# A change to a kernel

A Trainium2 kernel in raw Bass. Each change is traced through the code before it is run; then its result is given, and at the end why.

## The inputs

From the reference program:

~~~python
kernel_name = 'mk_seq_postln_d1_jaxref_r4_88f30e'
~~~

The reference program's inputs, by name, type and shape:

~~~text
L0_attn_x: float32 [16, 512, 256]
L0_attn_qkv_w: float32 [768, 256]
L0_attn_proj_w: float32 [256, 256]
L0_attn_proj_b: float32 [256]
L0_attn_slopes: float32 [16]
L0_ffn_routing_W: float32 [8, 256]
L0_ffn_expert_bias: float32 [8]
L0_ffn_sW1: float32 [256, 128]
L0_ffn_sb1: float32 [128]
L0_ffn_sW2: float32 [128, 256]
L0_ffn_sb2: float32 [256]
L0_ffn_rW1: float32 [8, 256, 128]
L0_ffn_rb1: float32 [8, 128]
L0_ffn_rW2: float32 [8, 128, 256]
L0_ffn_rb2: float32 [8, 256]
~~~

## The kernel

This version passes the check below. Parts that the changes do not touch are left out, as marked.

~~~python
from contextlib import ExitStack
import numpy as np
import concourse.bass as bass
from concourse import mybir
ALU = mybir.AluOpType
ACT = mybir.ActivationFunctionType
F32 = mybir.dt.float32
BF16 = mybir.dt.bfloat16
F16 = mybir.dt.float16
F32R = mybir.dt.float32r
AX = mybir.AxisListType.X
NB, T, C = 16, 512, 256
H, D = 16, 16
E = 8
# ... lines 15 to 44 stand in the diff
def bank_uses():
# ... lines 46 to 52 stand in the diff
def build(nc, A, out):
    with ExitStack() as ctx:
        _build(nc, ctx, A, out)
def _build(nc, ctx, A, out):
    def sb(name, shape, dt=F32):
        return ctx.enter_context(nc.sbuf_tensor(name, shape, dt))
    def ps(name, shape, dt=F32):
        return ctx.enter_context(nc.psum_tensor(name, shape, dt))
    def dr(name, shape, dt):
# ... lines 62 to 69 stand in the diff
    wqkv = sb("wqkv", [128, 2, 768])
    wp = sb("wp", [128, 4, C])
    w1 = [sb(f"w1_{i}", [128, 9, 2, 128]) for i in range(2)]
    w2 = sb("w2", [128, 9, C])
    rw = sb("rw", [128, 2, 32])
    b1 = sb("b1", [128, 9])
    ebb = sb("ebb", [128, 4, E])
    sb2 = sb("sb2", [128, C])
    rb2 = sb("rb2", [E, C])
# ... lines 79 to 96 stand in the diff
    sc = sb("sc", [128, 2, 16])
    scr = sb("scr", [128, 2, 16])
    z = sb("z", [128, 4, C])
    x1 = [sb(f"x1_{i}", [128, 4, C]) for i in range(2)]
    x1T = [sb(f"x1T_{i}", [128, 2, T]) for i in range(2)]
# ... lines 102 to 110 left out
    th = sb("th", [128, T])
    cf = sb("cf", [128, 2, T])
    zb = sb("zb", [128, T])
    hs = [sb(f"hs{i}", [128, T]) for i in range(2)]
    pS = [ps(f"pS{i}", [128, T]) for i in range(2)]
    pT = [ps(f"pT{i}", [128, T]) for i in range(2)]
# ... lines 117 to 142 stand in the diff
    s_th, s_a, s_hs, s_z2, s_o = (sem(n) for n in ("s_th", "s_a", "s_hs", "s_z2", "s_o"))
    G = bank_uses()
    SETS = 5
    def R(i):
        return rr[:, i, :, :]
    def RB(i):
        return rm[:, i, :].rearrange("p (t a) -> p t a", a=1).broadcast_to([128, 4, E])
# ... lines 150 to 165 stand in the diff
            e.dma_start(xT[:, :, :], A["xT"].rearrange("(c p) n -> p c n", p=128)[:, :, b * T:(b + 1) * T]
                        ).then_inc(l_xT, 16)
        def load_x(b):
            if b:
                e.wait_ge(s_x1, b)
            e.dma_start(z[:, :, :], A["x"][b].rearrange("(t p) c -> p t c", p=128)).then_inc(l_x, 16)
        def parts_out(b, i):
            half_, side = divmod(i, 2)
            hs_ = slice(half_ * 8, half_ * 8 + 8)
# ... lines 175 to 203 stand in the diff
            e.dma_start(d_sum[g % 2][:, :], pvs[16:128:32, g % SETS, :]).then_inc(sum_w[g % 2], 16)
        def sums_in(g):
# ... lines 206 to 212 left out
        def rec_rows(g):
            e.wait_ge(rec_w[g % 2], 16 * (g // 2 + 1))
            if g > 1:
                e.wait_ge(s_att, g - 1)
# ... lines 217 to 219 left out
        def comb_out(b):
            e.wait_ge(g_free, full("comb", 0, b))
            e.dma_start(d_comb, cT[:, :]).then_inc(comb_w, 16)
# ... lines 223 to 229 stand in the diff
        load_xT(0)
        e.dma_start(rope[:, 0, :], A["k_cos"]).then_inc(l_rope, 16)
        e.dma_start(rope[:, 1, :], A["k_sin"]).then_inc(l_rope, 16)
        e.dma_start(idf[:, :], A["k_idf"]).then_inc(l_id, 16)
        load_x(0)
        e.dma_start(wp[:, :, :], A["wp"]).then_inc(l_w, 16)
        for t_, e_ in stage:
            e.dma_start(t_.rearrange("p (e c n) -> p e c n", c=2, n=128), A["w1"][:, e_]).then_inc(l_w, 16)
        e.dma_start(w2[:, :, :], A["w2"]).then_inc(l_w, 16)
        e.dma_start(rw[:, :, :], A["rwT"]).then_inc(l_w, 16)
        e.dma_start(b1[:, :], A["b1"]).then_inc(l_w, 16)
        e.dma_start(sb2[:, :], A["sb2"].rearrange("(a c) -> a c", a=1).broadcast_to([128, C])).then_inc(l_w, 16)
        for t in range(4):
            e.dma_start(ebb[:, t, :], A["eb"].rearrange("(a c) -> a c", a=1).broadcast_to([128, E])).then_inc(l_w, 16)
# ... lines 244 to 252 stand in the diff
            if s > 16 and s % 16 == 3 and s <= NT + 3:
                m_rows_in((s - 3) // 16 - 1)
# ... lines 255 to 261 left out
                if (b := due(s, EVAC + 8 + 16 * g)) >= 0:
                    rec_rows(4 * b + g)
# ... lines 264 to 273 stand in the diff
                    assemble(2 * b + i)
            if (b := due(s, XT_LOAD)) > 0:
                load_xT(b)
            if (b := due(s, NORM1 + 1 - 64)) > 0:
                load_x(b)
            if (b := due(s, NORM2 + 1)) >= 0:
                e.wait_ge(s_o, b + 1)
                e.dma_start(out[b].rearrange("(t p) c -> p t c", p=128), x1[b % 2][:, :, :]).then_inc(out_w, 16)
# ... lines 282 to 310 stand in the diff
            e.wait_ge(s_exp, 4 * w + 4)
            e.wait_ge(g_free, full("v", 1, b))
            if kt == 0 and g > 0:
                e.wait_ge(s_ev, g)
            for hh in range(4):
                h = (g % 4) * 4 + hh
                last = e.matmul(pV[32 * hh:32 * hh + 32, :], vv[b % 2][:, kt, h, :], ee[:, w % 3, hh, :],
                                start=(kt == 0), stop=(kt == 3))
            last.then_inc(s_pv, 1)
# ... lines 320 to 352 stand in the diff
            if b == 0:
                e.wait_ge(l_id, 16)
            for t in range(4):
                last = e.transpose(pG[:, t * 128:t * 128 + 128], x1[b % 2][:, t, c * 128:c * 128 + 128], idf[:, :])
            last.then_inc(g_full, 1)
        def route(b):
            bank("route", 0, b)
            e.wait_ge(g_free, full("turn", 1, b))
            for n in range(4):
                for t in range(4):
                    last = e.matmul(pG[32 * t:32 * t + 32, 0:128], rw[:, n // 2, :],
                                    x1T[n % 2][:, n // 2, t * 128:t * 128 + 128], start=(n == 0), stop=(n == 3))
            last.then_inc(g_full, 1)
        def logits(b):
            bank("logits", 0, b)
            e.transpose(pG[:, 0:128], lgT[:, :], idf[:, :]).then_inc(g_full, 1)
        def comb(b):
            bank("comb", 0, b)
            e.wait_ge(s_comb, b + 1)
# ... lines 372 to 425 stand in the diff
            if (b := due(s, ROUTE)) >= 0:
                route(b)
            if (b := due(s, ROUTE + 1)) >= 0:
                logits(b)
# ... lines 430 to 437 stand in the diff
        def link(ins):
            nonlocal links
            links += 1
            ins.then_inc(s_link, 1)
# ... lines 442 to 456 stand in the diff
            e.transpose(mT[:, i, :], mp[:, i, :, :, :].rearrange("p h a t -> p (h a t)")).then_inc(s_mT, 1)
        def reciprocals(g):
# ... lines 459 to 461 left out
            e.reciprocal(scr[:, g % 2, :], sc[:, g % 2, :]).then_inc(s_rec, 1)
        def scale_att(g):
            e.wait_ge(rec_in[g % 2], 64 * (g // 2 + 1))
            e.tensor_tensor(pvs[:, g % SETS, :], pvs[:, g % SETS, :], rb[:, g % 2, :], ALU.mult).then_inc(s_att, 1)
        def shuffle(b, i):
            e.wait_ge(g_free, full("qk", i, b))
            if 4 * b + i:
                e.wait_ge(s_part, 4 * b + i)
            e.stream_shuffle(sh[:, :], raw[:, :], SWAP).then_inc(s_sh, 1)
        def rotate(i):
            e.wait_ge(s_sh, i + 1)
            if i == 0:
                e.wait_ge(l_rope, 32)
            link(e.tensor_tensor(raw[:, :], raw[:, :], rope[:, 0, :], ALU.mult))
# ... lines 476 to 489 stand in the diff
            e.wait_ge(g_full, full("proj", j, b))
            e.tensor_tensor(zz, pG[:, :], zz, ALU.add).then_inc(g_free, 1)
            e.wait_ge(g_free, full("proj", j, b))
# ... lines 493 to 500 left out
        def norm1(b):
# ... lines 502 to 506 left out
            for t in range(4):
                last = e.tensor_scalar(x1[b % 2][:, t, :], z[:, t, :], mv[:, 0, t, 0:1], rs[:, 0, t:t + 1],
# ... lines 509 to 544 left out
        def top(b, n):
            src = (7, 11)[n]
# ... lines 547 to 559 left out
            linked()
            if n == 0:
                link(e.scalar_tensor_tensor(R(11), R(8), -1e30, R(7), ALU.mult, ALU.add))
# ... lines 563 to 583 stand in the diff
            e.wait_ge(s_x1b, b + 1)
            e.tensor_tensor(xx, pD[j][:, :, :].rearrange("p t c -> p (t c)"), xx, ALU.add).then_inc(s_z2, 1)
            e.wait_ge(s_z2, 2 * b + j + 1)
            for t in (2 * j, 2 * j + 1):
                link(e.bn_stats(st[:, 1, t, :], x1[b % 2][:, t, :]))
        def norm2(b):
            e.wait_ge(s_pow, pows(b, 1))
            for t in range(4):
# ... lines 592 to 639 stand in the diff
            for c in range(2):
                if (b := due(s, TURN[c] + 1)) >= 0:
# ... lines 642 to 644 left out
            for g in range(4):
                if (b := due(s, EVAC + 5 + 16 * g)) >= 0:
                    reciprocals(4 * b + g)
# ... lines 648 to 654 stand in the diff
            if (b := due(s, NORM1)) >= 0:
                norm1(b)
            for part in range(2):
                if (b := due(s, SOFTPLUS + part)) >= 0:
                    softplus(b, part)
            for n in range(2):
# ... lines 661 to 667 stand in the diff
            if (b := due(s, NORM2)) >= 0:
# ... lines 669 to 684 stand in the diff
            w, hh = u // 4, u % 4
            e.wait_ge(s_t, u + 1)
# ... lines 687 to 694 stand in the diff
                e.wait_ge(g_full, full("proj", 1, (g - SETS) // 4))
            e.copy(pvs[:, g % SETS, :], pV[:, :]).then_inc(s_ev, 1)
        def qk(b, i):
            e.wait_ge(g_full, full("qk", i, b))
            if 4 * b + i:
                e.wait_ge(s_part, 4 * b + i)
            e.copy(raw[:, :], pG[:, :]).then_inc(g_free, 1)
        def v(b, j):
            e.wait_ge(g_full, full("v", j, b))
            if b == 0:
                e.wait_ge(s_set, 1)
            if b > 1:
                e.wait_ge(s_pv, 16 * (b - 1))
            e.copy(vv[b % 2][:, 2 * j:2 * j + 2, :, 0:16],
                   pG[:, :].rearrange("p (k h d) -> p k h d", k=2, h=H)).then_inc(g_free, 1)
# ... lines 710 to 717 left out
        def comb(b):
# ... lines 719 to 721 left out
            e.copy(cT[:, :], pG[0:E, 0:T]).then_inc(g_free, 1)
        def up(b, x):
            n = 9 * b + x
            e.wait_ge(g_full, full("up", x, b))
            if n > 0:
                e.wait_ge(s_hs, n)
            if n == 0:
                e.wait_ge(s_w1, 1)
            e.activation(zb[:, :], pG[:, :], ACT.Identity, bias=b1[:, x:x + 1]).then_inc(g_free, 1)
            e.wait_ge(g_free, full("up", x, b))
# ... lines 732 to 744 stand in the diff
            for g in range(4):
# ... lines 746 to 755 stand in the diff
                    turn_high(b, c)
            if (b := due(s, ROUTE)) >= 0:
                route(b)
            if (b := due(s, ROUTE + 3)) >= 0:
                e.wait_ge(s_lg, b + 1)
                e.activation(R(3), R(2), ACT.Exp).then_inc(s_u, 1)
# ... lines 762 to 768 stand in the diff
        ropes = 0
        def rotate(n):
            nonlocal ropes
            def step(out_, a, b_, op):
                nonlocal ropes
                ropes += 1
                e.tensor_tensor(out_, a, b_, op).then_inc(s_rope, 1)
            e.wait_ge(s_sh, n + 1)
# ... lines 777 to 795 stand in the diff
                if b == 0:
                    e.wait_ge(l_w, 224)
                for t in range(4):
                    last = e.tensor_tensor(x1[b % 2][:, t, :], x1[b % 2][:, t, :], sb2[:, :], ALU.add)
                last.then_inc(s_x1b, 1)
            if (b := due(s, SOFTPLUS + 2)) >= 0:
# ... lines 802 to 811 stand in the diff
    f = np.float32
    t = {}
    inv = (f(1.0) / (f(10000.0) ** (np.arange(0, D, 2, dtype=f) / f(D)))).astype(f)
    fr = (np.arange(T, dtype=f)[:, None] * inv[None, :]).astype(f)
    row = np.arange(128) % D
# ... lines 817 to 833 stand in the diff
def kernel(**inputs):
# ... lines 835 to 839 left out
    wp = np.zeros((4, 4, 32, C), np.float32)
# ... lines 841 to 843 left out
    w1 = np.concatenate([i["L0_ffn_sW1"][None], i["L0_ffn_rW1"]])
# ... lines 845 to 864 left out
~~~

## The check

Each version is built for the chip and then run in the instruction-level simulator with its race detector on. The run must end, and the outputs must be finite and agree with the reference within bounds. A version can fail by a data race, a semaphore race, a deadlock, NaN or inf, wrong values, a read of memory that it has not written, or a refusal by the build. The simulator fills memory that was never written with NaN and refuses most reads of bytes that still belong to an earlier tile.

## Change 1, to the kernel above

~~~diff
--- before.py
+++ after.py
@@ -15,30 +15,29 @@
 NT = NB * 64
 LAG = 29
 PVLAG = 5
-ROWS = 116
 EPS = 1e-5
-QPART = (0, 0, 1, 1, 0, 2)
-KPART = (0, 1, 0, 1, 2, 0)
+NBOUND = 7
 SWAP = [(i // 16) * 16 + (i % 16 + 8) % 16 for i in range(32)]
-QK = (-62, -53, -44, -34)
-V = (-13, -11)
-ASSEMBLE = (-24, -2)
-XT_LOAD = -73
+QK = ((-56, -55), (-40, -39), (-24, -23), (-8, -7))
+V = ((-36, -35), (-20, -19))
+XT_LOAD = -70
+ASSEMBLE = (-29, 6)
 EVAC = 46
-PROJ = (105, 107)
-NORM1 = 110
-TURN = (112, 114)
-ROUTE = 116
-UP = (119, 134, 138, 143, 147, 152, 156, 161, 165)
-SOFTPLUS = 120
-TOP2 = 126
-COMB = 129
-NORM2 = 172
-FIRST, LAST = -73, NT + 112
-BANK = ([(("qk", i), QK[i]) for i in range(4)] + [(("v", j), V[j]) for j in range(2)]
-        + [(("proj", j), PROJ[j]) for j in range(2)] + [(("turn", c), TURN[c]) for c in range(2)]
+PROJ = ((107, 107, 108, 108), (109, 109, 111, 111))
+NORM1 = 113
+TURN = (115, 116)
+ROUTE = 117
+UP = ((120, 120), (137, 137), (141, 141), (145, 145), (149, 149), (153, 153), (157, 157), (161, 161), (165, 165))
+DOWN = 3
+SOFTPLUS = 121
+TOP2 = 128
+COMB = 131
+NORM2 = 174
+FIRST, LAST = -57, NT + 114
+BANK = ([(("qk", i), QK[i][0]) for i in range(4)] + [(("v", j), V[j][0]) for j in range(2)]
+        + [(("proj", j), PROJ[j][0]) for j in range(2)] + [(("turn", c), TURN[c]) for c in range(2)]
         + [(("route", 0), ROUTE), (("logits", 0), ROUTE + 1), (("comb", 0), COMB)]
-        + [(("up", e), UP[e]) for e in range(9)])
+        + [(("up", e), UP[e][0]) for e in range(9)])
 def due(s, at):
     b, r = divmod(s - at, 64)
     return b if r == 0 and 0 <= b < NB else -1
@@ -46,7 +45,7 @@
     order = [(job, due(s, at)) for s in range(FIRST, LAST) for job, at in BANK if due(s, at) >= 0]
     return {use: n for n, use in enumerate(order)}
 def pows(b, k):
-    order = [(b_, k_) for s in range(FIRST, LAST) for k_, at in ((0, PROJ[1] + 1), (1, UP[8] + 5)) if (b_ := due(s, at)) >= 0]
+    order = [(b_, k_) for s in range(FIRST, LAST) for k_, at in ((0, PROJ[1][-1] + 1), (1, NORM2 - 1)) if (b_ := due(s, at)) >= 0]
     return order.index((b, k)) + 1
 def downs(n):
     return 10 * (n // 9) + n % 9 + 1
@@ -62,8 +61,8 @@
         return nc.dram_tensor(name, shape, dt, kind="Internal").ap()
     def sem(name):
         return ctx.enter_context(nc.semaphore(name))
-    qa = [sb(f"qa{i}", [128, 8, T], BF16) for i in range(3)]
-    ka = [sb(f"ka{i}", [128, 8, T], BF16) for i in range(3)]
+    qa = [sb(f"qa{i}", [128, 4, T]) for i in range(3)]
+    ka = [sb(f"ka{i}", [128, 4, T]) for i in range(3)]
     ee = sb("ee", [128, 3, 4, T])
     vv = [sb(f"vv{i}", [128, 4, H, 32]) for i in range(2)]
     xT = sb("xT", [128, 2, T])
@@ -79,18 +78,18 @@
     rope = sb("rope", [128, 2, T])
     raw = sb("raw", [128, T])
     sh = sb("sh", [128, T])
-    parts = sb("parts", [128, 3, T], BF16)
+    parts = sb("parts", [128, 2, T])
     idf = sb("idf", [128, 128])
-    tri = sb("tri", [128, 2, 128], BF16)
-    mA = sb("mA", [128, 2, H, 128], F16)
-    mB = sb("mB", [128, H, 128], F16)
+    tri = sb("tri", [128, 4, 128], BF16)
+    msk = sb("msk", [128, 2, 64], BF16)
+    mAB = sb("mAB", [128, 2, 8, 64], BF16)
     sl = sb("sl", [128, H])
-    slp = sb("slp", [128, 2, H])
-    slq = sb("slq", [128, 2, H], F16)
+    slb = sb("slb", [128, H], BF16)
+    slp = sb("slp", [128, 7, H])
     slc = sb("slc", [128, 1])
     negm = sb("negm", [128, 2, 4, 4])
-    mp = sb("mp", [128, 2, 4, 2, 4], BF16)
-    mT = sb("mT", [128, 2, 32], BF16)
+    mp = sb("mp", [128, 2, 4, 2, 4])
+    mT = sb("mT", [128, 2, 32])
     lgT = sb("lgT", [128, 128])
     pvs = sb("pvs", [128, 5, T])
     rb = sb("rb", [128, 2, T])
@@ -117,26 +116,26 @@
     pV = ps("pV", [128, T])
     pG = ps("pG", [128, T])
     pD = [ps(f"pD{i}", [128, 2, C]) for i in range(2)]
-    d_part = [dr(f"d_part{i}", [2, 3, H, D, T], BF16) for i in range(2)]
-    d_bias = dr("d_bias", [2, 3, 3, H, T], BF16)
-    d_m = dr("d_m", [2, 4, 4, 2, 4, 32], BF16)
+    d_part = [dr(f"d_part{i}", [2, 2, H, D, T], F32) for i in range(2)]
+    d_bias = [dr("d_qbias", [2 * NBOUND, H, T], F32), dr("d_kbias", [2 * NBOUND + 2, H, T], F32)]
+    d_m = dr("d_m", [2, 4, 4, 2, 4, 32], F32)
     d_sum = [dr(f"d_sum{i}", [4, T], F32) for i in range(2)]
     d_comb = dr("d_comb", [E, T], F32)
     d_rec = [dr(f"d_rec{i}", [4, T], F32) for i in range(2)]
-    hot, pos, pv_ = ee[:, 0, 1, 0:H], ee[:, 0, 0, 0:384], ee[:, 1, 0, 0:384]
-    pb = cf[:, :, :].rearrange("p a t -> p (a t)").bitcast(BF16)[:, 0:1536].rearrange("p (a t) -> p a t", a=3)
+    hot = ee[:, 1, 0, 0:H]
+    pos = ee[:, 0, :, :].rearrange("p a t -> p (a t)")[:, 0:30 * 64].rearrange("p (r e) -> p r e", e=64)
     stage = ((x1[0][:, :, :].rearrange("p t c -> p (t c)"), slice(0, 4)),
              (x1[1][:, :, :].rearrange("p t c -> p (t c)"), slice(4, 8)), (th[:, 0:C], slice(8, 9)))
-    l_qkv, l_xT, l_rope, l_sl, l_pos, l_ind, l_id, l_x, l_w = (
-        sem(n) for n in ("l_qkv", "l_xT", "l_rope", "l_sl", "l_pos", "l_ind", "l_id", "l_x", "l_w"))
+    l_qkv, l_xT, l_rope, l_sl, l_pos, l_id, l_x, l_w = (
+        sem(n) for n in ("l_qkv", "l_xT", "l_rope", "l_sl", "l_pos", "l_id", "l_x", "l_w"))
     b_w, comb_w, out_w, p_w = sem("b_w"), sem("comb_w"), sem("out_w"), sem("p_w")
     qk_in = [sem(f"qk_in{i}") for i in range(3)]
     m_w, m_in, sum_w, sum_in, rec_w, rec_in, cf_in = (
         [sem(f"{n}{i}") for i in range(2)] for n in ("m_w", "m_in", "sum_w", "sum_in", "rec_w", "rec_in", "cf_in"))
     s_s, s_max, s_t, s_exp, s_pv, s_ev = (sem(n) for n in ("s_s", "s_max", "s_t", "s_exp", "s_pv", "s_ev"))
     g_full, g_free, s_d = sem("g_full"), sem("g_free"), sem("s_d")
-    s_link, s_set, s_bias, s_mA, s_w1, s_rb2 = (
-        sem(n) for n in ("s_link", "s_set", "s_bias", "s_mA", "s_w1", "s_rb2"))
+    s_link, s_set, s_bias, s_slope, s_qscale, s_w1, s_w2 = (
+        sem(n) for n in ("s_link", "s_set", "s_bias", "s_slope", "s_qscale", "s_w1", "s_w2"))
     s_mT, s_sh, s_rec, s_att, s_rope, s_part = (sem(n) for n in ("s_mT", "s_sh", "s_rec", "s_att", "s_rope", "s_part"))
     s_ve, s_pow, s_x1, s_x1T, s_x1b = (sem(n) for n in ("s_ve", "s_pow", "s_x1", "s_x1T", "s_x1b"))
     s_lg, s_u, s_sp, s_act, s_comb = (sem(n) for n in ("s_lg", "s_u", "s_sp", "s_act", "s_comb"))
@@ -150,16 +149,17 @@
     def full(job, i, b):
         return G[(job, i), b] + 1
     def units_in(unit):
-        return 16 * 14 * (unit // 3 + 1)
+        return 16 * 16 * (unit // 3 + 1)
     block = ctx.enter_context(nc.Block())
     @block.sync
     def _(e):
         def bias_rows(u):
             hs_ = slice((u % 2) * 8, (u % 2) * 8 + 8)
-            e.dma_start(ka[u % 3][96:105, :, :],
-                        d_bias[0].rearrange("r p h t -> (r p) h t")[:, hs_, :]).then_inc(qk_in[u % 3], 16)
-            e.dma_start(qa[u % 3][105:114, :, :],
-                        d_bias[1].rearrange("r p h t -> (r p) h t")[:, hs_, :]).then_inc(qk_in[u % 3], 16)
+            for dst, src in ((qa[u % 3], d_bias[0]), (ka[u % 3], d_bias[1])):
+                for half_ in range(2):
+                    r0 = 64 * half_ + 48
+                    e.dma_start(dst[r0:r0 + (14 if src is d_bias[0] else 16), :, :],
+                                src[:, hs_].rearrange("r (a c) t -> c r a t", c=2)[half_]).then_inc(qk_in[u % 3], 16)
         def load_xT(b):
             if b:
                 e.wait_ge(g_full, full("v", 1, b - 1))
@@ -175,29 +175,33 @@
             e.wait_ge(s_part, 4 * b + i + 1)
             if b > 1:
                 e.wait_ge(qk_in[(2 * (b - 2) + half_) % 3], units_in(2 * (b - 2) + half_))
-            for p in range(3):
-                e.dma_start(d_part[b % 2][side, p, hs_].rearrange("h d t -> (h d) t"), parts[:, p, :]).then_inc(p_w, 16)
+            e.dma_start(d_part[b % 2][side].rearrange("p h d t -> h d p t")[hs_].rearrange("h d p t -> (h d) p t"),
+                        parts[:, :, :]).then_inc(p_w, 16)
         def assemble(u):
             if u > 2:
                 e.wait_ge(s_t, 32 * (u - 2))
             if u == 0:
-                e.wait_ge(b_w, 48)
+                e.wait_ge(b_w, 32)
             bias_rows(u)
             hs_ = slice((u % 2) * 8, (u % 2) * 8 + 8)
-            e.wait_ge(p_w, 48 * (2 * u + 2))
+            e.wait_ge(p_w, 16 * (2 * u + 2))
             for side in range(2):
                 dst = (qa, ka)[side][u % 3]
-                for n, p in enumerate((QPART, KPART)[side]):
-                    e.dma_start(dst[16 * n:16 * n + 16, :, :],
-                                d_part[u // 2 % 2][side, p, hs_].rearrange("h d t -> d h t")).then_inc(qk_in[u % 3], 16)
+                for n, p in enumerate(((0, 0, 1), (0, 1, 0))[side]):
+                    for half_ in range(2):
+                        r0 = 64 * half_ + 16 * n
+                        e.dma_start(dst[r0:r0 + 16, :, :],
+                                    d_part[u // 2 % 2][side, p, hs_].rearrange("(a c) d t -> c d a t", c=2)[half_]
+                                    ).then_inc(qk_in[u % 3], 16)
         def m_out(g):
             e.wait_ge(s_mT, g + 1)
             e.dma_start(d_m[g % 2].rearrange("a h p t i -> (a h p t) i"), mT[:, g % 2, :]).then_inc(m_w[g % 2], 16)
         def m_rows_in(g):
-            i, u, h0 = g % 2, g // 2, (g % 2) * 4
+            i, u = g % 2, g // 2
             e.wait_ge(m_w[i], 16 * (g // 2 + 1))
             for j in range(4):
-                e.dma_start(qa[u % 3][114:116, h0 + j, :].rearrange("p (t a i) -> p t a i", t=4, a=4),
+                r0 = 64 * (j % 2) + 62
+                e.dma_start(qa[u % 3][r0:r0 + 2, 2 * i + j // 2, :].rearrange("p (t a i) -> p t a i", t=4, a=4),
                             d_m[i][:, j].rearrange("a p t i -> p t a i")).then_inc(m_in[i], 16)
         def sums_out(g):
             e.wait_ge(s_ev, g + 1)
@@ -223,7 +227,7 @@
         def cf_load(b, x):
             n = 8 * b + x - 1
             if n > 1:
-                e.wait_ge(s_a, 9 * ((n - 2) // 8) + (n - 2) % 8 + 2)
+                e.wait_ge(s_a, n - 1)
             e.wait_ge(comb_w, 16 * (b + 1))
             e.dma_start(cf[:, x % 2, :], d_comb[x - 1:x].broadcast_to([128, T])).then_inc(cf_in[x % 2], 16)
         e.dma_start(wqkv[:, :, :], A["qkv_wT"].rearrange("(c p) n -> p c n", p=128)).then_inc(l_qkv, 16)
@@ -244,9 +248,8 @@
         e.dma_start(rb2[:, :], A["rb2"]).then_inc(l_w, 16)
         e.dma_start(wkey[:, :, :], A["k_key"]).then_inc(l_w, 16)
         e.wait_ge(s_bias, 1)
-        for p in range(3):
-            e.dma_start(d_bias[:, :, p].rearrange("s r h (c e) -> (h c) (s r) e", c=8),
-                        pb[:, p, 0:384].rearrange("p (k e) -> p k e", k=6)).then_inc(b_w, 16)
+        e.dma_start(d_bias[0].rearrange("r h (c e) -> (h c) r e", c=8), pos[:, 0:14, :]).then_inc(b_w, 16)
+        e.dma_start(d_bias[1].rearrange("r h (c e) -> (h c) r e", c=8), pos[:, 14:30, :]).then_inc(b_w, 16)
         for s in range(FIRST, LAST):
             if s > 16 and s % 16 == 1 and s <= NT + 1:
                 m_out((s - 1) // 16 - 1)
@@ -264,10 +267,10 @@
             if (b := due(s, COMB + 1)) >= 0:
                 comb_out(b)
             for x in range(1, 9):
-                if (b := due(s, COMB + 3 if x < 3 else UP[x - 2] + 2)) >= 0:
+                if (b := due(s, COMB + 3 if x < 3 else UP[x - 2][-1] + 2)) >= 0:
                     cf_load(b, x)
             for i in range(4):
-                if (b := due(s, QK[i] + 6)) >= 0:
+                if (b := due(s, QK[i][-1] + 6)) >= 0:
                     parts_out(b, i)
             for i in range(2):
                 if (b := due(s, ASSEMBLE[i])) >= 0:
@@ -282,29 +285,38 @@
         e.wait_ge(out_w, 16 * NB)
     @block.tensor
     def _(e):
-        def scores(s):
-            u, h, t = s // 32, (s // 4) % 16, s % 4
-            qs = slice(t * 128, t * 128 + 128)
+        def score_wait(s):
+            u = s // 32
             e.wait_ge(qk_in[u % 3], units_in(u))
-            if s == 0:
-                e.wait_ge(l_ind, 96)
-                e.wait_ge(s_set, 1)
             if s > 1:
                 e.wait_ge(s_max, s - 1)
-            e.matmul(pS[s % 2][:, :], qa[u % 3][0:114, h % 8, qs], ka[u % 3][0:114, h % 8, :], start=True, stop=False)
-            e.matmul(pS[s % 2][:, qs], tri[:, 1, :], mB[:, h, :], start=False, stop=True).then_inc(s_s, 1)
-        def turned_scores(u):
-            g, kt, hh = u // 16, (u % 16) // 4, u % 4
-            un, h = u // 32, (g % 4) * 4 + hh
-            ks = slice(kt * 128, kt * 128 + 128)
+        def score_rows(s):
+            u, i, t, hh = s // 32, (s // 8) % 4, (s % 8) // 2, s % 2
+            r = slice(64 * hh, 64 * hh + 62)
+            e.matmul(pS[s % 2][:, :], qa[u % 3][r, i, t * 128:t * 128 + 128].bitcast(F32R),
+                     ka[u % 3][r, i, :].bitcast(F32R), start=True, stop=False)
+        def score_block(s, a):
+            i, t, hh = (s // 8) % 8, (s % 8) // 2, s % 2
+            r, c0 = slice(64 * hh, 64 * hh + 64), t * 128 + 64 * a
+            last = e.matmul(pS[s % 2][:, c0:c0 + 64], tri[r, a, :], mAB[r, 1, i, :], start=False, stop=(a == 1))
+            if a == 1:
+                last.then_inc(s_s, 1)
+        def turned_wait(u):
+            g = u // 16
             e.wait_ge(m_in[g % 2], 64 * (g // 2 + 1))
-            if u == 0:
-                e.wait_ge(s_mA, 1)
             if u > 1:
                 e.wait_ge(s_exp, u - 1)
-            e.matmul(pT[u % 2][:, :], ka[un % 3][0:ROWS, h % 8, ks], qa[un % 3][0:ROWS, h % 8, :], start=True, stop=False)
-            e.matmul(pT[u % 2][:, ks], tri[:, 0, :], mA[:, 0, h, :], start=False, stop=False)
-            e.matmul(pT[u % 2][:, ks], tri[:, 0, :], mA[:, 1, h, :], start=False, stop=True).then_inc(s_t, 1)
+        def turned_rows(u):
+            un, kt, i, hh = u // 32, (u % 16) // 4, (u // 16 % 2) * 2 + (u % 4) // 2, u % 2
+            r = slice(64 * hh, 64 * hh + 64)
+            e.matmul(pT[u % 2][:, :], ka[un % 3][r, i, kt * 128:kt * 128 + 128].bitcast(F32R),
+                     qa[un % 3][r, i, :].bitcast(F32R), start=True, stop=False)
+        def turned_block(u, a):
+            kt, i, hh = (u % 16) // 4, (u // 16 % 4) * 2 + (u % 4) // 2, u % 2
+            r, c0 = slice(64 * hh, 64 * hh + 64), kt * 128 + 64 * a
+            last = e.matmul(pT[u % 2][:, c0:c0 + 64], tri[r, 2 + a, :], mAB[r, 0, i, :], start=False, stop=(a == 1))
+            if a == 1:
+                last.then_inc(s_t, 1)
         def weighted_values(w):
             g, kt = w // 4, w % 4
             b = g // 4
@@ -320,33 +332,38 @@
         def bank(job, i, b):
             if G[(job, i), b]:
                 e.wait_ge(g_free, G[(job, i), b])
-        def qk(b, i):
+        def qk(b, i, c):
             half_, side = divmod(i, 2)
             col = side * 256 + half_ * 128
-            bank("qk", i, b)
-            e.wait_ge(l_xT, 16 * (b + 1))
-            if b == 0:
-                e.wait_ge(l_qkv, 16)
-            e.matmul(pG[:, :], wqkv[:, 0, col:col + 128], xT[:, 0, :], start=True, stop=False)
-            e.matmul(pG[:, :], wqkv[:, 1, col:col + 128], xT[:, 1, :], start=False, stop=True).then_inc(g_full, 1)
-        def v(b, j):
-            bank("v", j, b)
-            for t in range(2):
-                for c in range(2):
-                    last = e.matmul(pG[:, t * C:(t + 1) * C], xT[:, c, (2 * j + t) * 128:(2 * j + t + 1) * 128],
-                                    wqkv[:, c, 512:768], start=(c == 0), stop=(c == 1))
-            last.then_inc(g_full, 1)
-        def proj(b, j):
-            bank("proj", j, b)
-            e.wait_ge(s_att, 4 * b + 4)
-            if b == 0:
-                e.wait_ge(l_w, 224)
-            for t in range(2):
-                for g in range(4):
-                    last = e.matmul(pG[:, t * C:(t + 1) * C],
-                                    pvs[:, (4 * b + g) % SETS, (2 * j + t) * 128:(2 * j + t + 1) * 128],
-                                    wp[:, g, :], start=(g == 0), stop=(g == 3))
-            last.then_inc(g_full, 1)
+            if c == 0:
+                bank("qk", i, b)
+                e.wait_ge(l_xT, 16 * (b + 1))
+                if b == 0:
+                    e.wait_ge(s_qscale, 1)
+            last = e.matmul(pG[:, :], wqkv[:, c, col:col + 128], xT[:, c, :], start=(c == 0), stop=(c == 1))
+            if c == 1:
+                last.then_inc(g_full, 1)
+        def v(b, j, t):
+            if t == 0:
+                bank("v", j, b)
+            for c in range(2):
+                last = e.matmul(pG[:, t * C:(t + 1) * C], xT[:, c, (2 * j + t) * 128:(2 * j + t + 1) * 128],
+                                wqkv[:, c, 512:768], start=(c == 0), stop=(c == 1))
+            if t == 1:
+                last.then_inc(g_full, 1)
+        def proj(b, j, n):
+            if n == 0:
+                bank("proj", j, b)
+                e.wait_ge(s_att, 4 * b + 4)
+                if b == 0:
+                    e.wait_ge(l_w, 224)
+            t = n // 2
+            for g in (2 * (n % 2), 2 * (n % 2) + 1):
+                last = e.matmul(pG[:, t * C:(t + 1) * C],
+                                pvs[:, (4 * b + g) % SETS, (2 * j + t) * 128:(2 * j + t + 1) * 128],
+                                wp[:, g, :], start=(g == 0), stop=(g == 3))
+            if n == 3:
+                last.then_inc(g_full, 1)
         def turn(b, c):
             bank("turn", c, b)
             e.wait_ge(s_x1, b + 1)
@@ -372,54 +389,73 @@
             for t in range(4):
                 last = e.transpose(pG[0:E, t * 128:t * 128 + 128], R(10)[:, t, :], idf[:, :])
             last.then_inc(g_full, 1)
-        def up(b, x):
-            bank("up", x, b)
-            e.wait_ge(g_free, full("turn", 1, b))
-            if b == 0:
-                e.wait_ge(s_w1, 1)
-            for c in range(2):
-                for k, (i, j) in enumerate(((0, 0), (0, 1), (1, 0))):
-                    last = e.matmul(pG[:, :], w1[i][:, x, c, :].bitcast(F32R), x1T[j][:, c, :].bitcast(F32R),
-                                    start=(c == 0 and k == 0), stop=(c == 1 and k == 2))
-            last.then_inc(g_full, 1)
-        def down(b, x):
+        def up(b, x, c):
+            if c == 0:
+                bank("up", x, b)
+                e.wait_ge(g_free, full("turn", 1, b))
+                if b == 0:
+                    e.wait_ge(s_w1, 1)
+            for k, (i, j) in enumerate(((0, 0), (0, 1), (1, 0))):
+                last = e.matmul(pG[:, :], w1[i][:, x, c, :].bitcast(F32R), x1T[j][:, c, :].bitcast(F32R),
+                                start=(c == 0 and k == 0), stop=(c == 1 and k == 2))
+            if c == 1:
+                last.then_inc(g_full, 1)
+        def down(b, x, half_):
             n = 9 * b + x
-            e.wait_ge(s_hs, n + 1)
-            if x == 0 and b > 0:
-                e.wait_ge(s_z2, 2 * b)
-            for t in range(4):
+            if half_ == 0:
+                e.wait_ge(s_hs, n + 1)
+                if n == 0:
+                    e.wait_ge(s_w2, 1)
+                if x == 0 and b > 0:
+                    e.wait_ge(s_z2, 2 * b)
+            for t in (2 * half_, 2 * half_ + 1):
                 last = e.matmul(pD[t // 2][:, t % 2, :], hs[n % 2][:, t * 128:t * 128 + 128], w2[:, x, :],
                                 start=(x == 0 and t % 2 == 0), stop=False, skip_group_check=True)
-            last.then_inc(s_d, 1)
+            if half_ == 1:
+                last.then_inc(s_d, 1)
         def down_bias(b):
-            if b == 0:
-                e.wait_ge(s_rb2, 1)
             for t in range(4):
                 last = e.matmul(pD[t // 2][:, t % 2, :], cT[:, t * 128:t * 128 + 128], rb2[:, :],
                                 start=False, stop=True, skip_group_check=True)
             last.then_inc(s_d, 1)
+        def step(s):
+            u = s - LAG
+            if 0 <= s < NT:
+                if s == 0:
+                    e.wait_ge(s_slope, 4)
+                score_wait(s)
+                score_rows(s)
+            if 0 <= u < NT:
+                turned_wait(u)
+                turned_rows(u)
+            for a in range(2):
+                if 0 <= s < NT:
+                    score_block(s, a)
+                if 0 <= u < NT:
+                    turned_block(u, a)
         for s in range(FIRST, LAST):
-            if 0 <= s < NT:
-                scores(s)
-            if 0 <= s - LAG < NT:
-                turned_scores(s - LAG)
+            step(s)
             w, r = divmod(s - LAG - PVLAG, 4)
             if r == 0 and 0 <= w < NT // 4:
                 weighted_values(w)
             for x in range(9):
-                if (b := due(s, UP[x] + 3)) >= 0:
-                    down(b, x)
-                    if x == 8:
-                        down_bias(b)
+                for half_ in range(2):
+                    if (b := due(s, UP[x][-1] + DOWN + half_)) >= 0:
+                        down(b, x, half_)
+                if x == 8 and (b := due(s, UP[x][-1] + DOWN + 2)) >= 0:
+                    down_bias(b)
             for i in range(4):
-                if (b := due(s, QK[i])) >= 0:
-                    qk(b, i)
+                for c in range(2):
+                    if (b := due(s, QK[i][c])) >= 0:
+                        qk(b, i, c)
             for j in range(2):
-                if (b := due(s, V[j])) >= 0:
-                    v(b, j)
+                for t in range(2):
+                    if (b := due(s, V[j][t])) >= 0:
+                        v(b, j, t)
             for j in range(2):
-                if (b := due(s, PROJ[j])) >= 0:
-                    proj(b, j)
+                for n in range(4):
+                    if (b := due(s, PROJ[j][n])) >= 0:
+                        proj(b, j, n)
             for c in range(2):
                 if (b := due(s, TURN[c])) >= 0:
                     turn(b, c)
@@ -430,8 +466,9 @@
             if (b := due(s, COMB)) >= 0:
                 comb(b)
             for x in range(9):
-                if (b := due(s, UP[x])) >= 0:
-                    up(b, x)
+                for c in range(2):
+                    if (b := due(s, UP[x][c])) >= 0:
+                        up(b, x, c)
     @block.vector
     def _(e):
         links = 0
@@ -442,15 +479,15 @@
         def linked():
             e.wait_ge(s_link, links)
         def row_max(s):
-            g, j, t = s // 16, (s // 4) % 4, s % 4
+            g, j, t = s // 16, (s % 16) // 8 * 2 + s % 2, (s % 8) // 2
             e.wait_ge(s_s, s + 1)
             e.tensor_reduce(negm[:, g % 2, j, t:t + 1], pS[s % 2][:, :], AX, ALU.max, negate=True).then_inc(s_max, 1)
         def m_split(g):
             i = g % 2
             e.wait_ge(s_max, 16 * g + 16)
-            link(e.tensor_copy(mp[:, i, :, 0, :], negm[:, i, :, :]))
-            linked()
-            link(e.tensor_tensor(mp[:, i, :, 1, :], negm[:, i, :, :], mp[:, i, :, 0, :], ALU.subtract))
+            link(e.tensor_copy(mp[:, i, :, 0, :].bitcast(F32R), negm[:, i, :, :]))
+            linked()
+            link(e.tensor_tensor(mp[:, i, :, 1, :].bitcast(F32R), negm[:, i, :, :], mp[:, i, :, 0, :], ALU.subtract))
             linked()
             if g > 1:
                 e.wait_ge(m_w[i], 16 * (g // 2))
@@ -476,14 +513,12 @@
             link(e.tensor_tensor(sh[:, :], sh[:, :], rope[:, 1, :], ALU.mult))
             linked()
             if i:
-                e.wait_ge(p_w, 48 * i)
-            link(e.tensor_tensor(parts[:, 0, :], raw[:, :], sh[:, :], ALU.add))
+                e.wait_ge(p_w, 16 * i)
             link(e.tensor_tensor(raw[:, :], raw[:, :], sh[:, :], ALU.add))
             linked()
-            link(e.tensor_tensor(parts[:, 1, :], raw[:, :], parts[:, 0, :], ALU.subtract))
-            link(e.tensor_tensor(raw[:, :], raw[:, :], parts[:, 0, :], ALU.subtract))
-            linked()
-            e.tensor_tensor(parts[:, 2, :], raw[:, :], parts[:, 1, :], ALU.subtract).then_inc(s_part, 1)
+            link(e.tensor_copy(parts[:, 0, :].bitcast(F32R), raw[:, :]))
+            linked()
+            e.tensor_tensor(parts[:, 1, :].bitcast(F32R), raw[:, :], parts[:, 0, :], ALU.subtract).then_inc(s_part, 1)
         def residual(b, j):
             zz = z[:, 2 * j:2 * j + 2, :].rearrange("p t c -> p (t c)")
             e.wait_ge(l_x, 16 * (b + 1))
@@ -563,21 +598,18 @@
             else:
                 link(e.tensor_tensor(R(10), R(8), R(9), ALU.add))
                 linked()
-                e.scalar_tensor_tensor(R(10), R(10), 0.5, R(7), ALU.mult, ALU.mult).then_inc(s_comb, 1)
+                e.tensor_tensor(R(10), R(10), R(7), ALU.mult).then_inc(s_comb, 1)
         def gate(b, x):
             n = 9 * b + x
             h_ = hs[n % 2]
-            e.wait_ge(g_free, full("up", x, b))
-            if n > 1:
-                e.wait_ge(s_d, downs(n - 2))
+            e.wait_ge(s_th, n + 1)
             if x == 0:
-                e.tensor_scalar(h_[:, :], zb[:, :], 0.5, None, ALU.mult).then_inc(s_a, 1)
+                if n > 1:
+                    e.wait_ge(s_d, downs(n - 2))
+                e.scalar_tensor_tensor(h_[:, :], th[:, :], 1.0, zb[:, :], ALU.add, ALU.mult).then_inc(s_hs, 1)
             else:
-                e.wait_ge(cf_in[x % 2], 16 * (4 * b + (x + 1) // 2))
-                e.tensor_tensor(h_[:, :], zb[:, :], cf[:, x % 2, :], ALU.mult).then_inc(s_a, 1)
-            e.wait_ge(s_a, n + 1)
-            e.wait_ge(s_th, n + 1)
-            e.scalar_tensor_tensor(h_[:, :], th[:, :], 1.0, h_[:, :], ALU.add, ALU.mult).then_inc(s_hs, 1)
+                e.wait_ge(s_a, 8 * b + x)
+                e.scalar_tensor_tensor(h_[:, :], th[:, :], 1.0, h_[:, :], ALU.add, ALU.mult).then_inc(s_hs, 1)
         def residual2(b, j):
             xx = x1[b % 2][:, 2 * j:2 * j + 2, :].rearrange("p t c -> p (t c)")
             e.wait_ge(s_d, 10 * (b + 1))
@@ -592,48 +624,58 @@
                 last = e.tensor_scalar(x1[b % 2][:, t, :], x1[b % 2][:, t, :], mv[:, 1, t, 0:1], rs[:, 1, t:t + 1],
                                        ALU.subtract, ALU.mult)
             last.then_inc(s_o, 1)
-        def spread(dst, m, p):
-            v_ = tri[:, m, :].rearrange("p (a j) -> p a j", a=1).broadcast_to([128, H, 128])
-            c_ = slq[:, p, :].rearrange("p (h a) -> p h a", a=1).broadcast_to([128, H, 128])
-            return e.tensor_tensor(dst, v_, c_, ALU.mult)
         for i in range(2):
             e.memset(vv[i][:, :, :, 16:32], 1.0)
         e.memset(half[:, 0, :], -0.5)
         e.memset(half[:, 1, :], 0.5).then_inc(s_set, 1)
-        e.wait_ge(l_sl, 32)
-        link(e.tensor_scalar(slp[:, 0, :], sl[:, :], -32.0, None, ALU.mult))
+        def P(n):
+            return slp[:, n, :]
+        e.wait_ge(l_sl, 48)
+        link(e.tensor_scalar(P(0), sl[:, :], 32.0, None, ALU.mult))
         linked()
-        link(e.tensor_scalar(slq[:, 0, :], slp[:, 0, :], 65504.0, -65504.0, ALU.min, ALU.max))
+        link(e.tensor_copy(slb[:, :], P(0)))
+        link(e.tensor_tensor(P(1), P(0), P(0), ALU.mult))
         linked()
-        link(e.tensor_tensor(slp[:, 1, :], slp[:, 0, :], slq[:, 0, :], ALU.subtract))
+        link(e.tensor_scalar(P(1), P(1), 1e-37, None, ALU.is_le))
+        link(e.tensor_copy(P(2), slb[:, :]))
         linked()
-        link(e.tensor_scalar(slq[:, 1, :], slp[:, 1, :], 65504.0, -65504.0, ALU.min, ALU.max))
+        link(e.tensor_tensor(P(3), P(0), P(1), ALU.add))
         linked()
-        spread(mB[:, :, :], 0, 0).then_inc(s_set, 1)
+        link(e.tensor_tensor(P(4), P(2), P(1), ALU.add))
+        link(e.reciprocal(P(5), P(3)))
+        linked()
+        link(e.tensor_tensor(P(5), P(4), P(5), ALU.mult))
+        link(e.reciprocal(P(6), P(4)))
+        linked()
+        link(e.scalar_tensor_tensor(P(6), P(3), 0.25, P(6), ALU.mult, ALU.mult))
+        e.wait_ge(l_qkv, 16)
+        for c in range(2):
+            q_ = wqkv[:, c, 0:256].rearrange("p (h d) -> p h d", h=H)
+            last = e.tensor_tensor(q_, q_, P(5).rearrange("p (h a) -> p h a", a=1).broadcast_to([128, H, D]), ALU.mult)
+        last.then_inc(s_qscale, 1)
         e.wait_ge(l_pos, 32)
-        link(e.tensor_tensor(hot, sl[:, :], hot, ALU.mult))
+        link(e.tensor_tensor(hot, P(2), hot, ALU.mult))
         linked()
         link(e.tensor_reduce(slc[:, :], hot, AX, ALU.add))
         linked()
-        link(e.tensor_scalar(pv_, pos, slc[:, 0:1], 32.0, ALU.mult, ALU.mult))
-        linked()
-        link(e.tensor_copy(pb[:, 0, 0:384], pv_))
-        linked()
-        link(e.tensor_tensor(pv_, pv_, pb[:, 0, 0:384], ALU.subtract))
-        linked()
-        link(e.tensor_copy(pb[:, 1, 0:384], pv_))
-        linked()
-        e.tensor_tensor(pb[:, 2, 0:384], pv_, pb[:, 1, 0:384], ALU.subtract).then_inc(s_bias, 1)
+        e.tensor_scalar(pos[:, 0:7, :], pos[:, 0:7, :], slc[:, 0:1], None, ALU.mult)
+        e.tensor_scalar(pos[:, 21:28, :], pos[:, 21:28, :], slc[:, 0:1], None, ALU.mult).then_inc(s_bias, 1)
+        for half_ in range(2):
+            r = slice(64 * half_, 64 * half_ + 64)
+            c_ = slp[r, 2, :].rearrange("p (i c a) -> p c i a", c=2, a=1)[:, half_].broadcast_to([64, 8, 64])
+            for k in range(2):
+                m_ = msk[r, k, :].rearrange("p (a j) -> p a j", a=1).broadcast_to([64, 8, 64])
+                e.tensor_tensor(mAB[r, k, :, :], m_, c_, ALU.mult).then_inc(s_slope, 1)
         for s in range(FIRST, LAST):
             if 0 <= s < NT:
                 row_max(s)
             if s > 0 and s % 16 == 0 and s <= NT:
                 m_split(s // 16 - 1)
             for x in range(9):
-                if (b := due(s, UP[x] + 1)) >= 0:
+                if (b := due(s, UP[x][-1] + 2)) >= 0:
                     gate(b, x)
             for j in range(2):
-                if (b := due(s, PROJ[j] + 1)) >= 0:
+                if (b := due(s, PROJ[j][-1] + 1)) >= 0:
                     residual(b, j)
                     if j == 1:
                         variances(0)
@@ -648,7 +690,7 @@
                 if (b := due(s, EVAC + 10 + 16 * g)) >= 0:
                     scale_att(4 * b + g)
             for i in range(4):
-                if (b := due(s, QK[i] + 1)) >= 0:
+                if (b := due(s, QK[i][-1] + 1)) >= 0:
                     shuffle(b, i)
                     if b == 0:
                         rotate(i)
@@ -661,7 +703,7 @@
                 if (b := due(s, TOP2 + n)) >= 0:
                     top(b, n)
             for j in range(2):
-                if (b := due(s, UP[8] + 4 + j)) >= 0:
+                if (b := due(s, NORM2 - 2 + j)) >= 0:
                     residual2(b, j)
                     if j == 1:
                         variances(1)
@@ -669,16 +711,13 @@
                 norm2(b)
             if s == -20:
                 e.wait_ge(l_w, 224)
-                for p in range(2):
-                    last = spread(mA[:, p, :, :], 1, p)
-                last.then_inc(s_mA, 1)
                 for t_, e_ in stage:
                     w_ = [w[:, e_, :, :].rearrange("p e c n -> p (e c n)") for w in w1]
                     link(e.tensor_copy(w_[0].bitcast(F32R), t_))
                     linked()
                     last = e.tensor_tensor(w_[1].bitcast(F32R), t_, w_[0], ALU.subtract)
                 last.then_inc(s_w1, 1)
-                e.tensor_scalar(rb2[:, :], rb2[:, :], 2.0, None, ALU.mult).then_inc(s_rb2, 1)
+                e.tensor_scalar(w2[:, :, :], w2[:, :, :], 0.5, None, ALU.mult).then_inc(s_w2, 1)
     @block.scalar
     def _(e):
         def exps(u):
@@ -687,8 +726,9 @@
             if w > 2:
                 e.wait_ge(s_pv, w - 2)
             if u == 0:
-                e.wait_ge(s_bias, 1)
-            e.activation(ee[:, w % 3, hh, :], pT[u % 2][:, :], ACT.Exp, scale=0.25).then_inc(s_exp, 1)
+                e.wait_ge(b_w, 32)
+            h = (u // 16 % 4) * 4 + hh
+            e.activation(ee[:, w % 3, hh, :], pT[u % 2][:, :], ACT.Exp, scale=slp[:, 6, h:h + 1]).then_inc(s_exp, 1)
         def evacuate(g):
             e.wait_ge(s_pv, 4 * g + 4)
             if g >= SETS:
@@ -732,13 +772,9 @@
             e.activation(th[:, :], zb[:, :], ACT.Tanh, scale=0.5).then_inc(s_th, 1)
         e.dma_start(sl[:, :], A["slopes"].rearrange("(a h) -> a h", a=1).broadcast_to([128, H])).then_inc(l_sl, 16)
         e.dma_start(tri[:, :, :], A["k_tri"]).then_inc(l_sl, 16)
+        e.dma_start(msk[:, :, :], A["k_msk"]).then_inc(l_sl, 16)
         e.dma_start(hot, A["k_hot"]).then_inc(l_pos, 16)
         e.dma_start(pos, A["k_pos"]).then_inc(l_pos, 16)
-        for i in range(3):
-            e.dma_start(qa[i][96:105, :, :], A["k_qind"].rearrange("r (a t) -> r a t", a=1).broadcast_to([9, 8, T])
-                        ).then_inc(l_ind, 16)
-            e.dma_start(ka[i][105:116, :, :], A["k_kind"].rearrange("r (a t) -> r a t", a=1).broadcast_to([11, 8, T])
-                        ).then_inc(l_ind, 16)
         for s in range(FIRST, LAST):
             if 0 <= s - LAG < NT:
                 exps(s - LAG)
@@ -746,10 +782,10 @@
                 if (b := due(s, EVAC + 16 * g)) >= 0:
                     evacuate(4 * b + g)
             for i in range(4):
-                if (b := due(s, QK[i])) >= 0:
+                if (b := due(s, QK[i][-1])) >= 0:
                     qk(b, i)
             for j in range(2):
-                if (b := due(s, V[j])) >= 0:
+                if (b := due(s, V[j][-1])) >= 0:
                     v(b, j)
             for c in range(2):
                 if (b := due(s, TURN[c])) >= 0:
@@ -762,7 +798,7 @@
             if (b := due(s, COMB)) >= 0:
                 comb(b)
             for x in range(9):
-                if (b := due(s, UP[x])) >= 0:
+                if (b := due(s, UP[x][-1])) >= 0:
                     up(b, x)
     @block.gpsimd
     def _(e):
@@ -777,19 +813,28 @@
             step(raw[:, :], raw[:, :], rope[:, 0, :], ALU.mult)
             step(sh[:, :], sh[:, :], rope[:, 1, :], ALU.mult)
             e.wait_ge(s_rope, ropes)
-            e.wait_ge(p_w, 48 * n)
-            step(parts[:, 0, :], raw[:, :], sh[:, :], ALU.add)
+            e.wait_ge(p_w, 16 * n)
             step(raw[:, :], raw[:, :], sh[:, :], ALU.add)
             e.wait_ge(s_rope, ropes)
-            step(parts[:, 1, :], raw[:, :], parts[:, 0, :], ALU.subtract)
-            step(raw[:, :], raw[:, :], parts[:, 0, :], ALU.subtract)
+            ropes += 1
+            e.tensor_copy(parts[:, 0, :].bitcast(F32R), raw[:, :]).then_inc(s_rope, 1)
             e.wait_ge(s_rope, ropes)
-            e.tensor_tensor(parts[:, 2, :], raw[:, :], parts[:, 1, :], ALU.subtract).then_inc(s_part, 1)
+            e.tensor_tensor(parts[:, 1, :].bitcast(F32R), raw[:, :], parts[:, 0, :], ALU.subtract).then_inc(s_part, 1)
+        def weigh(b, x):
+            n = 9 * b + x
+            e.wait_ge(g_free, full("up", x, b))
+            if n > 1:
+                e.wait_ge(s_d, downs(n - 2))
+            e.wait_ge(cf_in[x % 2], 16 * (4 * b + (x + 1) // 2))
+            e.tensor_tensor(hs[n % 2][:, :], zb[:, :], cf[:, x % 2, :], ALU.mult).then_inc(s_a, 1)
         def rstd(b, k):
             e.wait_ge(s_ve, pows(b, k))
             e.tensor_tensor(rs[:, k, :], ve[:, k, :], half[:, 0, 0:4], ALU.pow).then_inc(s_pow, 1)
         for s in range(FIRST, LAST):
-            if (b := due(s, PROJ[1] + 1)) >= 0:
+            for x in range(1, 9):
+                if (b := due(s, UP[x][-1] + 1)) >= 0:
+                    weigh(b, x)
+            if (b := due(s, PROJ[1][-1] + 1)) >= 0:
                 rstd(b, 0)
             if (b := due(s, TURN[1] + 1)) >= 0:
                 e.wait_ge(g_full, full("turn", 1, b))
@@ -802,10 +847,10 @@
                 e.wait_ge(s_sp, b + 1)
                 e.tensor_tensor(R(7).rearrange("p t e -> p (t e)"), R(6).rearrange("p t e -> p (t e)"), half[:, 1, :],
                                 ALU.pow).then_inc(s_act, 1)
-            if (b := due(s, UP[8] + 5)) >= 0:
+            if (b := due(s, NORM2 - 1)) >= 0:
                 rstd(b, 1)
             for i in range(4):
-                if (b := due(s, QK[i] + 1)) > 0:
+                if (b := due(s, QK[i][-1] + 1)) > 0:
                     rotate(4 * b + i)
 def tables():
     bf = mybir.dt.np(BF16)
@@ -817,17 +862,21 @@
     t["k_cos"] = np.ascontiguousarray(np.cos(fr).astype(f)[:, row % 8].T)
     sign = np.where(row < 8, f(-1), f(1))[:, None]
     t["k_sin"] = np.ascontiguousarray(np.sin(fr).astype(f)[:, row % 8].T * sign)
-    j = np.arange(128)
     t["k_hot"] = (np.arange(128)[:, None] // 8 == np.arange(H)[None, :]).astype(f)
-    t["k_tri"] = np.stack([(j[None, :] <= j[:, None]), (j[:, None] < j[None, :])], 1).astype(bf)
-    x = np.arange(T)
-    kv = np.stack([(x - 128 * (r + 1)) * (x // 128 == r) for r in range(3)])
-    qv = np.stack([-(x - 128 * (r + 1)) * (x // 128 > r) for r in range(3)])
-    pos = np.stack([kv, qv]).reshape(6, 8, 64).transpose(1, 0, 2).reshape(8, 384)
-    t["k_pos"] = np.tile(pos, (16, 1)).astype(f)
-    t["k_qind"] = np.repeat(np.stack([x // 128 > r for r in range(3)]), 3, 0).astype(bf)
-    t["k_kind"] = np.concatenate([np.repeat(np.stack([x // 128 == r for r in range(3)]), 3, 0),
-                                  np.ones((2, T), bool)]).astype(bf)
+    k = np.arange(64)
+    below = k[:, None] < k[None, :]
+    tri = np.zeros((64, 4, 128), bool)
+    for a in range(2):
+        tri[:, a, 64 * a:64 * a + 64] = below
+        tri[:, 2 + a, 64 * a:64 * a + 64] = k[None, :] <= k[:, None]
+    t["k_tri"] = np.tile(tri, (2, 1, 1)).astype(bf)
+    t["k_msk"] = -np.tile(np.stack([below, k[None, :] <= k[:, None]], 1), (2, 1, 1)).astype(f)
+    t["k_msk"] = t["k_msk"].astype(bf)
+    c, r, e = np.arange(8)[:, None, None], np.arange(NBOUND)[None, :, None], np.arange(64)[None, None, :]
+    above = np.broadcast_to(c > r, (8, NBOUND, 64))
+    here = np.broadcast_to(c == r, (8, NBOUND, 64))
+    pos = np.concatenate([above, -(64 * (c - r - 1) + e) * above, (e - 64) * here, here, np.ones((8, 2, 64))], 1)
+    t["k_pos"] = np.tile(pos, (16, 1, 1)).astype(f)
     t["k_idf"] = np.eye(128, dtype=f)
     t["k_key"] = np.broadcast_to((8 - np.arange(E)).astype(f), (128, 4, E)).copy()
     return t
~~~

### Trace

1. The hunks, in order.
- Constants: `QK`, `V`, `PROJ`, `UP` become tuples. `QK[3] = (-8, -7)`, `V = ((-36, -35), (-20, -19))`, `XT_LOAD = -70`, `FIRST = -57`. `BANK` orders the uses of `pG` by the first entry.
- `pows`: the second power moves to `NORM2 - 1`.
- Buffers: `qa`, `ka` become fp32 `[128, 4, T]`. `parts`, `mp`, `mT`, `d_part`, `d_bias`, `d_m` become fp32. `msk`, `mAB`, `slb` are new; `pos` and `hot` move inside `ee`.
- Semaphores: `s_slope`, `s_qscale`, `s_w2` replace `l_ind`, `s_mA`, `s_rb2`.
- Sync: `units_in` is 256 per unit; `bias_rows`, `parts_out`, `assemble`, `m_rows_in` get new rows and counts on `p_w`, `b_w`; `cf_load` waits `s_a >= n - 1`.
- Tensor: scores on 64-partition halves into `pS`, `pT`; `qk`, `v`, `proj`, `up`, `down` split into steps.
- Vector: `row_max` indices, `rotate`, `gate`, the slope setup, scaling of `wqkv` and `w2`.
- Scalar: `exps` waits `b_w`, scale from `slp[:, 6]`; the `k_qind`/`k_kind` loads go.
- GpSimd: `rotate` shortened, `weigh` added. Tables rebuilt.

2. Counts. `bias_rows` issues 2 × 2 = 4 DMAs and `assemble` 2 × 3 × 2 = 12. That is 16 × 16 = 256 on `qk_in`, equal to `units_in`. `parts_out` is one DMA, so `16 * (2 * u + 2)` counts 2u + 2 of them. `b_w` gets two DMAs (32), `l_sl` three (48), `s_slope` four increments. All agree.

3. Are all rows of `qa` and `ka` written, now that the indicator loads are gone? Per half, rows 0 to 47 come from `assemble`. `bias_rows` fills 48 to 61 of `qa` and 48 to 63 of `ka`. Rows 62 and 63 of `qa` come from `m_rows_in` (`r0 = 64 * (j % 2) + 62`, column `2 * i + j // 2`). `score_rows` reads `slice(64 * hh, 64 * hh + 62)` and stops short of them. `turned_rows` reads 64 rows after `turned_wait` on `m_in`. For u = 0..15 it reads columns 0 and 1, written for g = 0. The removed `l_ind` wait has nothing left to guard.

4. Row tiles in PSUM. The Trainium skill, "PSUM — Partial Sum Buffer", warns that two row tiles must not write one bank at once. `hh = s % 2` picks both the rows and `pS[s % 2]`; `u % 2` does the same for `pT`. Each bank therefore sees one row tile.

5. The slope setup on VectorE. `P(5)` is finished before the `linked()` ahead of the `P(6)` product, so the `q_` multiply reads settled data. `P(6)` is linked, and the `linked()` after the `hot` multiply covers it. `s_bias` follows, then the two DMAs, then `b_w`, which `exps` waits for at u = 0. That same wait keeps `exps` from overwriting `pos` in `ee[:, 0]` before the DMAs have read it. `mAB` reaches TensorE through `e.wait_ge(s_slope, 4)`, the scaled `wqkv` through `s_qscale`.

6. Operands. `qa` and `ka` are written by fp32 DMAs and read as `F32R` through a bitcast, and GpSimd now writes `F32R`. The Trainium skill does not say whether the build accepts either, so this stays open as a risk. SBUF shrinks: `qa`/`ka` stay at 8 KiB each, `mA` and `mB` (12 KiB) go, and `mAB` (2 KiB) and `parts` (+1 KiB) add less.

7. The order of `pG` uses for batch 0, by first slot: qk0 at -56 (G = 0), qk1 at -40 (1), v0 at -36 (2), qk2 at -24 (3), v1 at -20 (4), qk3 at -8 (5). Before the change the four `QK` slots ended at -34 and `V` came last, at -13 and -11.

8. Does the reload of the single `xT` buffer still wait for its last reader? `load_xT` holds one wait, unchanged: `e.wait_ge(g_full, full("v", 1, b - 1))`. For b = 1 that is `g_full >= 5`, met when v(0, 1) completes at slot -19. `due(s, XT_LOAD)` gives b = 1 at s = -6. The readers of `xT` in batch 0 now include `e.matmul(pG[:, :], wqkv[:, c, col:col + 128], xT[:, c, :], ...)` of qk(0, 3) at slots -8 and -7. These raise `g_full` to 6, one more than the wait asks.

9. Does another wait on the sync queue close the gap? Before s = -6 it runs `parts_out` at `QK[i][-1] + 6` = -49, -33, -17, and `assemble(0)` at -29. The latest wait is `s_part >= 3`, from `rotate(2)`, which descends from qk(0, 2). `parts_out(0, 3)`, which would imply qk(0, 3), is at -1, after the load. `m_out` and `m_rows_in` need s > 16. Lines 255 to 261 are left out; the printed neighbours hang on `EVAC` = 46 and later. On the tensor side qk(0, 3) waits `g_free >= 5` and `l_xT >= 16`, which the first load already met. Nothing orders the DMA write of batch 1 into `xT` against the two matmul reads of qk(0, 3). The same holds for every later batch.

10. The moved `V` against `s_pv`. ScalarE's `v` waits `e.wait_ge(s_pv, 16 * (b - 1))`. For b = 2 it sits at s = 93 and needs w = 15, issued at s = 34 + 60 = 94. No other `pG` job is due at 93, so TensorE reaches slot 94. For b = 3, v(3, 0) occupies 156 and 157, and the copy needs `s_pv >= 32`, from w = 31 at s = 158. `UP[6] = (157, 157)` puts up(0, 6) at 157, next in `BANK` order. Its `bank` call waits for the `g_free` of that copy. TensorE stops at 157, never issues w = 31, and ScalarE never copies: a deadlock at slot 157.

11. The expert path. `s_a` now counts only `weigh`, eight per batch. `cf_load` with n = 2 (x = 3) waits `s_a >= 1`, the reader of the same `cf` slot (x = 1). `gate(0, 1)` waits `8 * b + x` = 1. `zb` is rewritten after `s_hs >= n`, and `gate` waits `s_a` before raising `s_hs`, so `weigh` has read it. The 0.5 moved into `w2`, behind `s_w2`, and the doubling of `rb2` went with the halving in `top`.

12. Weighing. Two faults follow from printed lines. The unordered write and read of `xT` (steps 8 and 9) exists on every schedule and arises around slot -6, before any score is computed. The deadlock of step 10 is equally certain but lies at slot 157, far later. A refusal over the `F32R` operands would come earlier still, but no printed line or stated rule shows it. The forecast is a data race on `xT` between `load_xT(1)` and qk(0, 3), with the deadlock as the second outcome.

Verdict before the run: it fails with a data race (chance of passing: 2 in 100).

### Result

The version failed with a data race.

~~~text
RaceCondition: Single-core race (core 0)
WRITE(xT) without proper synchronization with prior op READ(xT) which is PE instruction #15, but this WRITE is only synchronized with PE instructions through #14. The current op is SDMA packets on HWDGE queue of SP (qSPDynamicHW) engines 0,1,2,3,4,5,6,7,8,9,10,11,12,13,14,15 (#41 on engine 0).
Prior Instruction I-2645 :  PE Matmult wait:S[s_qscale]>=1 out=[dt.float32@pG_set:[[512, 128], [1, 512]]] in=[dt.float32@xT_set:[[1024, 128], [1, 512]], dt.float32@wqkv_set+384:[[1536, 128], [1, 128]]] start_tensor_calc=True stop_tensor_calc=False tile_size=(128, 128) tile_position=(0, 0) 
Current Instruction I-100 :  SP DMACopy wait:S[g_full]>=5 out=[dt.float32@xT_set:[[1024, 128], [512, 2], [1, 512]]] in=[dt.float32@in_xT_set+512:[[8192, 128], [1048576, 2], [1, 512]]] queue=qSPDynamicHW mode=Copy oob_is_err=True cce_op=AluOpType.bypass single_packet=False ant_dge_precooked=True  update:S[l_xT]+=16
~~~

## Trying a fix

Steps 8 and 9 found it: `load_xT(1)` waits `g_full >= 5` while #15 is qk(0, 3)'s first read. The reload must wait for `full("qk", 3, b - 1)`. Step 10's ordering slip also occurs at slots 108 and 120, where unfinished `pG` jobs block others; `V` and `UP[0]` move.

~~~diff
--- before.py
+++ after.py
@@ -20,5 +20,5 @@
 SWAP = [(i // 16) * 16 + (i % 16 + 8) % 16 for i in range(32)]
 QK = ((-56, -55), (-40, -39), (-24, -23), (-8, -7))
-V = ((-36, -35), (-20, -19))
+V = ((-34, -33), (-30, -29))
 XT_LOAD = -70
 ASSEMBLE = (-29, 6)
@@ -28,5 +28,5 @@
 TURN = (115, 116)
 ROUTE = 117
-UP = ((120, 120), (137, 137), (141, 141), (145, 145), (149, 149), (153, 153), (157, 157), (161, 161), (165, 165))
+UP = ((121, 121), (137, 137), (141, 141), (145, 145), (149, 149), (153, 153), (157, 157), (161, 161), (165, 165))
 DOWN = 3
 SOFTPLUS = 121
@@ -163,5 +163,5 @@
         def load_xT(b):
             if b:
-                e.wait_ge(g_full, full("v", 1, b - 1))
+                e.wait_ge(g_full, full("qk", 3, b - 1))
             e.dma_start(xT[:, :, :], A["xT"].rearrange("(c p) n -> p c n", p=128)[:, :, b * T:(b + 1) * T]
                         ).then_inc(l_xT, 16)
~~~

The reload now follows qk(b - 1, 3), and the `v` reads come earlier on TensorE. v(3, 0) starts at 158, after w = 31. Modulo 64, `V` takes 30, 31, 34 and 35, clear of `proj` at 43 to 47; up(b, 0) at 57 follows the second half of qk. The left-out evacuations around `TURN` and `logits`, and the numbers of the new score path, are untested risks, so passing is likely but not sure. Chance of passing: 66 in 100.

The patched version passed the check.

The run confirms the patch as a whole: the race is gone and no deadlock appears, though the patched version was not run on a chip. The reload now names the last reader of `xT`, with no order beyond what one buffer needs, so the fault is cured. It gives up three of the change's slot choices, for `V[0]`, `V[1]` and `UP[0]`, and keeps the rest. No run tested any hunk alone.

## Why change 1 failed

The rule that decides it comes from the code and the message: a refill must be ordered after every earlier read of the buffer. Before the change `V` came after every `QK` slot, so the same wait covered all readers.

A second rule, from the loop order on TensorE: once a `pG` job has begun, nothing that its end or the freeing of the bank after it needs may stand behind another job's `bank` wait. At slot 108 the `v` loop runs before the `proj` loop. v(2, 1) then waits for the `g_free` of proj(0, 0), whose parts n = 2 and 3 stand behind it in the same slot. At slot 120 up(0, 0) follows the first half of qk(2, 3) in the same way. These blocks are recounted from the code; the race stopped the failing version first.

A chip would likely be harmed: the Trainium skill, "Trainium Architecture — The Big Picture", states that engines synchronize only through semaphores, so qk(0, 3) may read batch 1's data.

The trace in hindsight. Steps 7 to 9 decided it, and they hold. Step 9 rested partly on left-out sync lines; the message confirms that nothing there closed the gap.

The `F32R` doubt of step 6 is settled: the build accepted the kernel, and the patched version passed the check.

Step 10 names a real block through `s_pv`, but not the first one. Its "TensorE stops at 157", and step 12's "lies at slot 157", are too late: with the race alone cured, TensorE would already stop at slot 108. No run shows any of these deadlocks by itself.

To carry over. When a change reorders the time slots of jobs that read a shared buffer, recompute which job is now the last reader and check that the refill is ordered after that job and after every other reader. When it also splits jobs over several slots, check modulo the batch period that no other job of the same bank starts, in issue order, inside one. Check also that nothing the freeing of the bank depends on is issued behind the next job's wait, as with w = 31 in step 10.
